# A change to a kernel

A Trainium2 kernel in raw Bass. Each change is traced through the code before it is run; then its result is given, and at the end why.

## The inputs

From the reference program:

~~~python
kernel_name = 'mk_recurrent_d2_jaxref_r8_4c1522'
~~~

The reference program's inputs, by name, type and shape:

~~~text
L0_attn_x: float32 [8, 512, 256]
L0_attn_Wq: float32 [256, 256]
L0_attn_Wk: float32 [64, 256]
L0_attn_Wv: float32 [64, 256]
L0_attn_Wo: float32 [256, 256]
L0_ffn_W1: float32 [1024, 256]
L0_ffn_W2: float32 [256, 1024]
L0_ffn_W3: float32 [1024, 256]
L1_attn_Wq: float32 [256, 256]
L1_attn_Wk: float32 [256, 256]
L1_attn_Wv: float32 [256, 256]
L1_attn_Wo: float32 [256, 256]
L1_attn_lambda_q1: float32 [8]
L1_attn_lambda_k1: float32 [8]
L1_attn_lambda_q2: float32 [8]
L1_attn_lambda_k2: float32 [8]
L1_attn_subln_weight: float32 [16]
L1_ffn_gate_w: float32 [8, 256]
L1_ffn_gate_bias: float32 [8]
L1_ffn_shared_gw: float32 [704, 256]
L1_ffn_shared_dw: float32 [256, 352]
L1_ffn_up_w: float32 [8, 352, 256]
L1_ffn_down_w: float32 [8, 256, 176]
~~~

## The kernel

This version passes the check below. Parts that the changes do not touch are left out, as marked.

~~~python
import math
from contextlib import ExitStack
import concourse.bass as bass
from concourse import mybir
F32 = mybir.dt.float32
F32R = mybir.dt.float32r
BF16 = mybir.dt.bfloat16
I32 = mybir.dt.int32
ALU = mybir.AluOpType
ACT = mybir.ActivationFunctionType
AX = mybir.AxisListType
P = 128
T = 512
NT = T // P
C = 256
KC = C // P
B = 8
G4 = 4
UNITS = (4, 8)
U0 = (0, UNITS[0])
U_ALL = sum(UNITS)
DH = (16, 8)
DV = 16
NV = (4, 16)
ROWS = (48, 32)
EXP_SCALE = (1.0 / math.sqrt(16), 1.0 / math.sqrt(8))
HT = (8, 14)
J_ALL = sum(HT)
SHARED_T = 3
NE = 8
EH = 176
EPS = 1e-5
LAMBDA_INIT = 0.8 - 0.6 * math.exp(-0.3 * 12)
BIG = 3.0e38
QK_MAX = 1.0e18
RSQRT_MAGIC = 1597463007.0
MROW = P - 1
PACKS = 11
SCORE_PACKS = [(0, g, 1) for g in (2, 3, 0, 1)] + [(1, g, 1) for g in (2, 3, 0, 1)] + [(2, 2, 2), (2, 0, 2), (3, 0, 4)]
BIAS_PACKS = {2: 1, 3: 2, 6: 3, 7: 4, 9: 5, 10: 6}
POOL_PACKS_TO = (2, 6, 9)
MAX_PACKS = [(3, g, 1) for g in range(4)] + [(2, g, 1) for g in range(4)] + [(1, 0, 2), (1, 2, 2), (0, 0, 4)]
PACKS_TO = (4, 8, 10, 11)
SLOPES = [float((2.0 ** -0.5) ** (h + 1)) for h in range(16)]
TILE_IN = {1: 2, 2: 4, 3: 6}
TILE_AFTER = {0: 1, 1: 3, 2: 5, 3: 7, 4: 14, 5: 15, 6: 16, 7: 17, 8: 18, 9: 19, 10: 20, 11: 21}
FRONT_TILES = (8, 9, 10, 11, 12, 13)
UP_SLOTS = 3
RINGS_AHEAD = (0, 1, 2)
UP_EARLY = 8
UP_INSIDE = 9
RMS_STEPS = 17
PROJ = [
# ... lines 54 to 56 left out
PASSES = ((0, 0), (0, 1), (1, 0))
UP_STEPS = KC * len(PASSES)
def layer_of(u):
    return 0 if u < UNITS[0] else 1
def q_slot(u):
    return (0, 1, 1, 0)[u] if u < UNITS[0] else u % 2
def k_slot(u):
    return u if u < UNITS[0] else u % 2
def q_rows(u):
    return 64 * (u // 2)
def last_of_layer(u):
    return u in (UNITS[0] - 1, U_ALL - 1)
def layer_tile(j):
    return (0, j) if j < HT[0] else (1, j - HT[0])
def gate_segments(n):
    r, out = P * n, []
    while r < P * n + P:
        e = r // EH
        m = min(EH * (e + 1), P * n + P) - r
        out.append((e, r - P * n, m))
        r += m
    return out
def gated_layers_kernel(nc, x_in, w0_qk, w0_v, w0_o, w_up, w0_down, w1_qk, w1_v, w1_o, w1_down,
                        w1_gate, gate_bias, lambdas, subln, c_ident, c_hadamard, c_dist, c_causal, out):
    with ExitStack() as ctx:
        def sb(name, shape, dt=F32):
            return ctx.enter_context(nc.sbuf_tensor(name, shape, dt))
        each_batch = {}
        batch = [0]
        def sem(name, each=0):
            s = ctx.enter_context(nc.semaphore(name))
            body_sems.append(s)
            each_batch[s.num] = each
            return s
        def so_far(s, n):
            return n + each_batch[s.num] * batch[0]
        def before(s, n):
            return n + each_batch[s.num] * (batch[0] - 1)
        def clear(sems):
            first, last = sems[0].num, sems[-1].num
            assert last - first + 1 == len(sems)
            nc.sync.sem_clear(range(first, last + 1))
        body_sems = []
        dram = lambda name, shape: nc.dram_tensor(name, shape, F32, kind="Internal").ap()
# ... lines 101 to 115 left out
        causal_bf = sb("causal_bf", [P, G4, P], BF16)
        mask_strip = sb("mask_strip", [P, T], BF16)
        dist = sb("dist", [P, T])
        minus_half = sb("minus_half", [P, 4])
# ... lines 120 to 149 left out
        bank = [ctx.enter_context(nc.psum_tensor(f"bank{i}", [P, 512], F32)) for i in range(8)]
        MX, SC, PV, MISC, FB = bank[0:2], bank[2:4], bank[4], bank[5], bank[6:8]
# ... lines 152 to 165 left out
        s_small = sem("constants_loaded")
        s_mask = sem("masks_ready")
        s_big = sem("other_weights_loaded")
        s_fw = sem("butterflies_done")
# ... lines 170 to 176 left out
        hadamard = tb[:, 0:P]
        causal_f = tb[:, P:2 * P]
        n_ustage = 4
        raw = [(slots[:, 0:2, :].rearrange("p a n -> p (a n)")[:, 0:640], wqk[0], w0_qk),
# ... lines 181 to 201 left out
        packs = (PACKS, PACKS * (U_ALL - 1))
        s_mp, s_mr, s_mT = two("max_scores_in_psum", packs), two("max_reduced", packs), two("max_transposed", turns)
        s_mc, s_mrow = two("max_copied", turns), two("max_row_loaded", (16, 16 * (U_ALL - 1)))
        s_ring = {u: sem(f"ring_of_unit_{u}_loaded", 32) for u in RINGS_AHEAD}
        s_ringn = [sem("ring_even_loaded", 16 * 5 * 4), sem("ring_odd_loaded", 16 * (2 + 5 * 4))]
# ... lines 207 to 240 left out
        def stage(i, part):
            return slots[:, 2 * i + part, :]
        def wait_images(eng, l, tiles):
            for i in range(tiles):
                eng.wait_ge(s_img[l][i], so_far(s_img[l][i], 32))
        def wait_images_before(eng):
            for s in s_img[0]:
                eng.wait_ge(s, before(s, 32))
        def mx(u):
            return (0, 0) if u == 0 else (1, u - 1)
        def third_apart(u):
            return UNITS[0] <= u < U_ALL - 1
        def probs_of(u, kt):
            if kt == 3:
                return probs[:, 1, :, 3 * P:T]
            if kt == 2 and third_apart(u):
                return xn[0][:]
            return probs[:, kt % 2, :, 0:T - P * kt]
        def readers_of_place(u, kt):
            if kt == 0:
                return 4 * (u - 1) + (1 if third_apart(u - 1) else 3)
            if kt == 2 and not third_apart(u):
                return 4 * u + 1
            return 4 * (u - 1) + kt + 1
        def wait_place(eng, u, kt):
            if readers_of_place(u, kt) > 0:
                eng.wait_ge(s_pv, so_far(s_pv, readers_of_place(u, kt)))
        def load_x(sp, t0):
            sp.dma_start(xin[:], x_in[t0, :].rearrange("(t p) c -> p t c", p=P)).then_inc(s_x, 16)
        def write_images(sp, l, tiles):
            for i in tiles:
                is_q, _, m, h0 = PROJ[l][i]
                d = DH[l]
                img = (q_img if is_q else k_img)[l][h0:h0 + m // d]
                sp.wait_ge(s_phi[l], so_far(s_phi[l], i + 1))
                high, low = (slice(0, 2), 2) if is_q else (slice(0, 3, 2), 1)
                rows = img.rearrange("h (d t) n -> (h d) t n", d=d)
                sp.dma_start(rows[:, high, :], stage(i, 0)[0:m, :].unsqueeze(1).to_broadcast([m, 2, T]))\
                    .then_inc(s_img[l][i], 16)
                sp.wait_ge(s_plo[l], so_far(s_plo[l], i + 1))
                sp.dma_start(rows[:, low, :], stage(i, 1)[0:m, :]).then_inc(s_img[l][i], 16)
        def ring_load(sp, u):
            l = layer_of(u)
            w = u - U0[l]
            s, ks = q_slot(u), k_slot(u)
# ... lines 286 to 299 left out
        def wait_ring(eng, u):
            if u == 0:
                eng.wait_ge(s_ring[0], so_far(s_ring[0], 32))
            elif u in RINGS_AHEAD:
                if batch[0]:
                    eng.wait_ge(s_ring[u], before(s_ring[u], 32))
            else:
                first = (4, 3)[u % 2]
                eng.wait_ge(s_ringn[u % 2], so_far(s_ringn[u % 2], 16 * sum(2 if layer_of(i) == 0 else 5 for i in range(first, u + 1, 2))))
        def max_row(sp, u):
            k, n = mx(u)
            sp.wait_ge(s_mc[k], so_far(s_mc[k], n + 1))
            sp.dma_start(qring[layer_of(u)][MROW:MROW + 1, q_slot(u), :, :].rearrange("a g (t n) -> a (g t) n", t=NT)
                         .bitcast(F32), mneg[:].bitcast(F32)).then_inc(s_mrow[k], 16)
        def up_load(sp, j, done=None):
            if j == UP_SLOTS and batch[0]:
                sp.wait_ge(s_ahead, before(s_ahead, 2))
            if j > UP_SLOTS:
                sp.wait_ge(s_u, so_far(s_u, j - UP_SLOTS))
            sp.dma_start(upring[:, j % UP_SLOTS].rearrange("p a h k n -> p (a h k n)").bitcast(F32), up_img[j])\
                .then_inc(done or s_up[j % UP_SLOTS], 16)
        def up_load_next(sp, j):
            if j == 0:
                sp.wait_ge(s_u, so_far(s_u, J_ALL - 1))
            sp.dma_start(upring[:, j].rearrange("p a h k n -> p (a h k n)").bitcast(F32), up_img[j]).then_inc(s_uppre[j], 16)
        def product(out_ap, a, b, part_a, part_b, first=0, count=KC * len(PASSES)):
            steps = [(k, pa, pb) for k in range(KC) for pa, pb in PASSES]
            for n in range(first, first + count):
                k, pa, pb = steps[n]
                last = nc.tensor.matmul(out_ap, part_a(a, pa, k), part_b(b, pb, k), start=(n == 0),
                                        stop=(n == len(steps) - 1))
            return last
        def pe_turn(pe, l, half):
            pe.wait_ge(s_xn[l], so_far(s_xn[l], half + 1))
            if half:
                pe.wait_ge(s_xnlo[l], so_far(s_xnlo[l], KC))
            for k in range(KC):
                for tt in (2 * half, 2 * half + 1):
                    last = nc.tensor.transpose(MX[k][:, tt * P:(tt + 1) * P], xn[l][:, tt, k * P:(k + 1) * P], ident[:])
            last.then_inc(s_xnTp[l], 1)
        def token_half(half):
            return slice(0, T) if half is None else slice(half * T // 2, (half + 1) * T // 2)
        def pe_project(pe, l, i, half=None):
            _, c0, m, _ = PROJ[l][i]
            cols = token_half(half)
            if l == 0 and i == 2:
                pe.wait_ge(s_pc[0], so_far(s_pc[0], 1))
            bk = [[MX[0], MX[1], MX[0]], [SC[0], SC[1], MX[0], MX[1]]][l][i]
            last = product(bk[0:m, cols], wqk[l], xnT[l], lambda w, p, k: w[:, p, k, c0:c0 + m],
                           lambda t, p, k: t[:, p, k, cols])
            if half != 0:
                last.then_inc(s_proj[l], 1)
        def pe_v(pe, l, tts=range(NT)):
            w = DV * NV[l]
            if l == 0:
                pe.wait_ge(s_pc[0], so_far(s_pc[0], 2))
            for tt in tts:
                o = MX[1][:, tt * w:(tt + 1) * w] if l == 0 else (PV, MISC)[tt // 2][:, (tt % 2) * w:(tt % 2 + 1) * w]
                last = product(o, xnT[l], wv[l], lambda t, p, k: t[:, p, k, tt * P:(tt + 1) * P],
                               lambda w_, p, k: w_[:, p, k, :])
            if tt == NT - 1:
                last.then_inc(s_vp[l], 1)
        def pe_max_pack(pe, u, i):
            l, s, ks = layer_of(u), q_slot(u), k_slot(u)
            k, done = mx(u)
            n = PACKS * done + i
            qt, g0, heads = MAX_PACKS[i]
            w = P * (qt + 1)
            if n >= 2:
                pe.wait_ge(s_mr[k], so_far(s_mr[k], n - 1))
            bk = MX[n % 2]
            for g in range(g0, g0 + heads):
                last = nc.tensor.matmul(bk[:, (g - g0) * w:(g - g0 + 1) * w], qring[l][0:MROW, s, g, qt * P:(qt + 1) * P],
                                        kring[l][0:MROW, ks, 0:w], start=True, stop=True)
            if l == 1 and heads == 1:
                last.then_inc(s_mp[k], 1)
                return
            diag = bk[:, 0:heads * w].rearrange("p (g n) -> p g n", g=heads)[:, :, qt * P:w]
            nc.tensor.matmul(diag, ident_bf[:], causal_bf[:, 0:heads, :], start=False, stop=True,
                             skip_group_check=True).then_inc(s_mp[k], 1)
        def pe_max_turn(pe, u):
            k, n = mx(u)
            pe.wait_ge(s_mr[k], so_far(s_mr[k], PACKS * (n + 1)))
            nc.tensor.transpose(MX[n % 2][0:G4 * NT, 0:P], nmax[:, u % 2].rearrange("p g t -> p (g t)"), ident[:])\
                .then_inc(s_mT[k], 1)
        def pe_score_pack(pe, u, i):
            l, s, ks = layer_of(u), q_slot(u), k_slot(u)
            n = PACKS * u + i
            kt, g0, heads = SCORE_PACKS[i]
            w = T - P * kt
            if n >= 2:
                of, j = divmod(n - 2, PACKS)
                if layer_of(of) == 0 and j in BIAS_PACKS:
                    pe.wait_ge(s_bs, so_far(s_bs, len(BIAS_PACKS) * of + BIAS_PACKS[j]))
                else:
                    pe.wait_ge(s_exp, so_far(s_exp, n - 1))
            if i == 0 and u:
                pe.wait_ge(s_mrow[1], so_far(s_mrow[1], 16 * u))
            if n < 2 and batch[0]:
                if i == 0:
                    pe.wait_ge(s_mrow[0], before(s_mrow[0], 16))
                pe.wait_ge(s_gx, before(s_gx, 4))
            nc.tensor.matmul(SC[n % 2][:, 0:heads * w].rearrange("p (g n) -> p g n", g=heads),
                             kring[l][:, ks, kt * P:(kt + 1) * P],
                             qring[l][:, s, g0:g0 + heads, kt * P:T], start=True, stop=True).then_inc(s_sc, 1)
        def pe_pv(pe, u, kt):
            l = layer_of(u)
            if l == 0:
                pe.wait_ge(s_exp, so_far(s_exp, PACKS * u + PACKS_TO[kt]))
                if kt < NT - 1:
                    pe.wait_ge(s_pm2, so_far(s_pm2, 3 * u + kt + 1))
            else:
                pe.wait_ge(s_pm, so_far(s_pm, 4 * (u - U0[1]) + kt + 1))
            if kt == 0 and u:
                pe.wait_ge(s_ot, so_far(s_ot, u))
            for g in range(G4):
                hv = u if l == 0 else 2 * (u - U0[1]) + g // 2
                last = nc.tensor.matmul(PV[32 * g:32 * g + DV + 1, kt * P:T], v[l][:, kt, hv, :],
                                        probs_of(u, kt)[:, g, :], start=(kt == 0),
                                        stop=(kt == NT - 1), skip_group_check=True)
            last.then_inc(s_pv, 1)
        def pe_out_turn(pe, u):
            pe.wait_ge(s_ot, so_far(s_ot, u + 1))
            if u:
                pe.wait_ge(s_on, so_far(s_on, u))
            for tt in range(NT):
                last = nc.tensor.transpose(MISC[:, tt * P:(tt + 1) * P], ot[:, tt * P:(tt + 1) * P], ident[:])
            last.then_inc(s_oTp, 1)
        def pe_up(pe, j, half, first=0, count=UP_STEPS, tokens=None):
            l, _ = layer_tile(j)
            cols = token_half(tokens)
            if first == 0 and tokens != 1:
                pe.wait_ge((s_gu, s_h)[half], so_far((s_gu, s_h)[half], j))
                if j == HT[0]:
                    pe.wait_ge(s_fo, so_far(s_fo, half + 1))
                if half == 0 and j >= UP_SLOTS:
                    pe.wait_ge(s_up[j % UP_SLOTS], so_far(s_up[j % UP_SLOTS], 16 * (j // UP_SLOTS)))
                elif half == 0 and batch[0]:
                    pe.wait_ge(s_uppre[j], before(s_uppre[j], 16))
            last = product(FB[half][:, cols], upring, xnT[l], lambda w, p, k: w[:, j % UP_SLOTS, p, half, k, :],
                           lambda t, p, k: t[:, p, k, cols], first, count)
            if first + count == UP_STEPS and tokens != 0:
                last.then_inc((s_g, s_u)[half], 1)
        def pe_up_ahead(pe, half, first=0, count=UP_STEPS):
            last = product(FB[half][:], upring, xnT[0], lambda w, p, k: w[:, 0, p, half, k, :],
                           lambda t, p, k: t[:, p, k, :], first, count)
            if first + count == UP_STEPS:
                last.then_inc(s_ahead, 1)
        def pe_up_between(pe, j, i, halves=2, packs=PACKS):
            for n in range(UP_STEPS * halves * i // packs, UP_STEPS * halves * (i + 1) // packs):
                pe_up(pe, j + n // (2 * UP_STEPS), n // UP_STEPS % 2, n % UP_STEPS, 1)
        def pe_router(pe, tts):
            for tt in tts:
                last = product(MX[1][:, tt * NE:(tt + 1) * NE], xnT[1], wgate,
                               lambda t, p, k: t[:, p, k, tt * P:(tt + 1) * P], lambda w, p, k: w[:, p, k, :])
            if tt == NT - 1:
                last.then_inc(s_rp, 1)
        def pe_down(pe, l, tt, part=None):
            js = range(HT[l]) if part is None else part
            for j in js:
                if tt == 0 and j == 0:
                    pe.wait_ge(s_gu, so_far(s_gu, (HT[0], J_ALL)[l]))
                    pe.wait_ge(s_h, so_far(s_h, (HT[0], J_ALL)[l] - 1))
                    if l == 1:
                        pe.wait_ge(s_hw, so_far(s_hw, HT[1] - SHARED_T - 1))
                if tt == 0 and j == HT[l] - 1:
                    pe.wait_ge(s_h, so_far(s_h, (HT[0], J_ALL)[l]))
                    if l == 1:
                        pe.wait_ge(s_hw, so_far(s_hw, HT[1] - SHARED_T))
                last = nc.tensor.matmul(FB[tt // 2][:, (tt % 2) * C:(tt % 2 + 1) * C], hbuf[:, j, tt * P:(tt + 1) * P],
                                        wdown[l][:, j, :], start=(j == 0), stop=(j == HT[l] - 1))
            if tt % 2 and js[-1] == HT[l] - 1:
                last.then_inc(s_dn, 1)
        def pe_o_turn(pe, l):
            pe.wait_ge(s_on, so_far(s_on, (UNITS[0], U_ALL)[l]))
            if l == 1:
                pe.wait_ge(s_rm, so_far(s_rm, RMS_STEPS))
            for k in range(KC):
                for tt in range(NT):
                    last = nc.tensor.transpose((PV, MISC)[k][:, tt * P:(tt + 1) * P], o_sb[l][:, tt, k * P:(k + 1) * P],
                                               ident[:])
                last.then_inc(s_oTt, 1)
        def pe_attention_out(pe, l, half):
            pe.wait_ge(s_oTs, so_far(s_oTs, 2 * (l + 1)))
            for tt in (2 * half, 2 * half + 1):
                for k in range(KC):
                    last = nc.tensor.matmul(SC[half][:, (tt % 2) * C:(tt % 2 + 1) * C], oT[:, k, tt * P:(tt + 1) * P],
                                            wo[l][:, k, :], start=(k == 0), stop=(k == KC - 1))
            last.then_inc(s_so, 1)
        def act_turn(act, l, half):
            for k in range(KC):
                act.wait_ge(s_xnTp[l], so_far(s_xnTp[l], half + 1))
                nc.scalar.copy(xnT[l][:, 0, k, half * 256:half * 256 + 256],
                               MX[k][:, half * 256:half * 256 + 256]).then_inc(s_xnhi[l], 1)
        def act_project(act, l, i):
            m = PROJ[l][i][2]
            act.wait_ge(s_pc[l], so_far(s_pc[l], i + 1))
            nc.scalar.copy(stage(i, 0)[0:m, :].bitcast(F32R), stage(i, 1)[0:m, :]).then_inc(s_phi[l], 1)
        def act_v(act, l):
            act.wait_ge(s_vp[l], so_far(s_vp[l], 1))
            if l == 0:
                last = nc.scalar.copy(v[0][:, :, :, 0:DV], MX[1][:, 0:256].rearrange("p (t h d) -> p t h d", t=NT, h=4))
            else:
                for i in range(2):
                    last = nc.scalar.copy(v[1][:, 2 * i:2 * i + 2, :, 0:DV],
                                          (PV, MISC)[i][:].rearrange("p (t h d) -> p t h d", t=2, h=16))
            last.then_inc(s_v[l], 1)
        def act_strips(act, u):
            for g in (2, 3):
                last = nc.scalar.activation(estrip[:, u % 2, g - 2, :], dist[:], ACT.Exp, scale=-SLOPES[4 * u + g])
            last.then_inc(s_es if u else s_es0, 1)
        def act_max_copy(act, u):
            k, n = mx(u)
            act.wait_ge(s_mT[k], so_far(s_mT[k], n + 1))
            if n:
                act.wait_ge(s_mrow[1], so_far(s_mrow[1], 16 * n))
            elif k and batch[0]:
                act.wait_ge(s_mrow[0], before(s_mrow[0], 16))
            nc.scalar.activation(mneg[:], MX[n % 2][0:G4 * NT, 0:P], ACT.Copy,
                                 scale=(1.0, -1.0)[layer_of(u)]).then_inc(s_mc[k], 1)
        def act_exps(act, u, i):
            n = PACKS * u + i
            kt, g0, heads = SCORE_PACKS[i]
            w = T - P * kt
            pr = probs_of(u, kt)[:, g0:g0 + heads, :]
            scores = SC[n % 2][:, 0:heads * w].rearrange("p (g n) -> p g n", g=heads)
            scale = EXP_SCALE[layer_of(u)]
            biased = layer_of(u) == 0 and i in BIAS_PACKS
            if not biased:
                act.wait_ge(s_sc, so_far(s_sc, n + 1))
                wait_place(act, u, kt)
            if u == U0[1] and i == 0:
                wait_images(act, 1, 4)
            if u == 0 and i == 0 and batch[0]:
                wait_images_before(act)
            if biased:
                act.wait_ge(s_bs, so_far(s_bs, len(BIAS_PACKS) * u + BIAS_PACKS[i]))
            nc.scalar.activation(pr, pr if biased else scores, ACT.Exp, scale=scale).then_inc(s_exp, 1)
        def act_tanh(act, j):
            if j:
                act.wait_ge(s_g, so_far(s_g, j))
                act.wait_ge(s_gu, so_far(s_gu, j))
            elif batch[0]:
                act.wait_ge(s_ahead, before(s_ahead, 1))
            if j == HT[0]:
                act.wait_ge(s_fo, so_far(s_fo, 2))
            nc.scalar.activation(tb[:], FB[0][:], ACT.Tanh, scale=0.5).then_inc(s_t, 1)
        def act_tanh_down(act, l, half):
            act.wait_ge(s_dn, so_far(s_dn, 2 * l + half + 1))
            act.wait_ge(s_gu, so_far(s_gu, (HT[0], J_ALL)[l]))
            if half:
                act.wait_ge(s_fo, so_far(s_fo, 2 * l + half))
            nc.scalar.activation(tb[:], FB[half][:], ACT.Tanh, scale=0.5).then_inc(s_t, 1)
        def act_pv_copy(act, u):
            act.wait_ge(s_pv, so_far(s_pv, 4 * (u + 1)))
            if u:
                act.wait_ge(s_oTp, so_far(s_oTp, u))
            nc.scalar.copy(ot[:], PV[:]).then_inc(s_ot, 1)
        def act_o_turn(act, l):
            for k in range(KC):
                act.wait_ge(s_oTt, so_far(s_oTt, 2 * l + k + 1))
                nc.scalar.copy(oT[:, k, :], (PV, MISC)[k][:]).then_inc(s_oTs, 1)
        def dve_norm(dve, l, half):
            dve_stats(dve, l, half)
            dve_apply(dve, l, half)
        def dve_stats(dve, l, half):
            src = (xin, x)[l]
            for tt in (2 * half, 2 * half + 1):
                nc.vector.bn_stats(stats[:, tt, :], src[:, tt, :]).then_inc(s_stat[l], 1)
            dve.wait_ge(s_stat[l], so_far(s_stat[l], 2 * half + 2))
            for tt in (2 * half, 2 * half + 1):
                nc.vector.bn_aggr(mv[:, tt, :], stats[:, tt, :]).then_inc(s_aggr[l], 1)
        def dve_apply(dve, l, half):
            src = (xin, x)[l]
            dve.wait_ge(s_rstd[l], so_far(s_rstd[l], half + 1))
            for tt in (2 * half, 2 * half + 1):
                last = nc.vector.tensor_scalar(xn[l][:, tt, :], src[:, tt, :], mv[:, tt, 0:1], rstd[:, tt:tt + 1],
                                               ALU.subtract, ALU.mult)
            last.then_inc(s_xn[l], 1)
        def pool_norm(pool, l, half):
            tts = slice(2 * half, 2 * half + 2)
            pool.wait_ge(s_aggr[l], so_far(s_aggr[l], 2 * half + 2))
            nc.gpsimd.tensor_scalar(rstd[:, tts], mv[:, tts, 1], EPS, None, ALU.add).then_inc(s_veps[l], 1)
            pool.wait_ge(s_veps[l], so_far(s_veps[l], half + 1))
            nc.gpsimd.tensor_tensor(rstd[:, tts], rstd[:, tts], minus_half[:, 0:2], ALU.pow).then_inc(s_rstd[l], 1)
        def dve_turn(dve, l, half):
            for k in range(KC):
                dve.wait_ge(s_xnhi[l], so_far(s_xnhi[l], 2 * half + k + 1))
                cols = slice(half * 256, half * 256 + 256)
                nc.vector.tensor_tensor(xnT[l][:, 1, k, cols], MX[k][:, cols], xnT[l][:, 0, k, cols].bitcast(F32),
                                        ALU.subtract).then_inc(s_xnlo[l], 1)
        def dve_project(dve, l, i):
            m = PROJ[l][i][2]
            bk = [[MX[0], MX[1], MX[0]], [SC[0], SC[1], MX[0], MX[1]]][l][i]
            dve.wait_ge(s_proj[l], so_far(s_proj[l], i + 1))
            if l == 1:
                nc.vector.tensor_scalar(stage(i, 1)[0:m, :], bk[0:m, :], QK_MAX, -QK_MAX, ALU.min,
                                        ALU.max).then_inc(s_pc[1], 1)
            else:
                nc.vector.tensor_copy(stage(i, 1)[0:m, :], bk[0:m, :]).then_inc(s_pc[0], 1)
        def project_low(engine, eng, l, i):
            m = PROJ[l][i][2]
            eng.wait_ge(s_phi[l], so_far(s_phi[l], i + 1))
            engine.tensor_tensor(stage(i, 1)[0:m, :].bitcast(F32R), stage(i, 1)[0:m, :], stage(i, 0)[0:m, :],
                                 ALU.subtract).then_inc(s_plo[l], 1)
        def dve_maxima(dve, u, i):
            qt, g0, heads = MAX_PACKS[i]
            w = P * (qt + 1)
            k, done = mx(u)
            n = PACKS * done + i
            dve.wait_ge(s_mp[k], so_far(s_mp[k], n + 1))
            if i == 0 and done >= 2:
                dve.wait_ge(s_mT[1], so_far(s_mT[1], done - 1))
            if i == 0 and k == 1 and done < 2 and batch[0]:
                turned = (s_mT[1], s_mT[0])[done]
                dve.wait_ge(turned, before(turned, turns[1 - done]))
            l = layer_of(u)
            if l == 1 and heads == 1:
                scores = MX[n % 2][:, 0:w]
                nc.vector.tensor_tensor_reduce(scores, scores, mask_strip[:, T - w:T], 1.0, -BIG, ALU.add, ALU.max,
                                               nmax[:, u % 2, g0, qt:qt + 1]).then_inc(s_mr[k], 1)
                return
            nc.vector.tensor_reduce(nmax[:, u % 2, g0:g0 + heads, qt],
                                    MX[n % 2][:, 0:heads * w].rearrange("p (g n) -> p g n", g=heads),
                                    AX.X, ALU.max, negate=(l == 0)).then_inc(s_mr[k], 1)
        def dve_bias(dve, u, i):
            n = PACKS * u + i
            kt, g0, _ = SCORE_PACKS[i]
            w = T - P * kt
            dve.wait_ge(s_sc, so_far(s_sc, n + 1))
            if n == min(BIAS_PACKS) and batch[0]:
                wait_images_before(dve)
            wait_place(dve, u, kt)
            heads = ((0, 1), range(G4))[kt // 3] if kt > 1 else (g0,)
            for g in heads:
                last = nc.vector.scalar_tensor_tensor(probs_of(u, kt)[:, g, :], dist[:, 0:w],
                                                      -SLOPES[4 * u + g] / EXP_SCALE[0],
                                                      SC[n % 2][:, (g - g0) * w:(g - g0 + 1) * w], ALU.mult, ALU.add)
            last.then_inc(s_bs, 1)
        def pool_distances(pool, u, kt):
            w = T - P * kt
            pool.wait_ge(s_exp, so_far(s_exp, PACKS * u + POOL_PACKS_TO[kt]))
            if u:
                pool.wait_ge(s_es, so_far(s_es, u))
            elif batch[0]:
                pool.wait_ge(s_es0, before(s_es0, 1))
            pr = probs_of(u, kt)[:, 2:4, :]
            nc.gpsimd.affine_select(pr[:, :, 0:P], pr[:, :, 0:P], [[0, 2], [1, P]], ALU.is_ge, 0.0, base=0,
                                    channel_multiplier=-1).then_inc(s_pc2, 1)
            pool.wait_ge(s_pc2, so_far(s_pc2, 3 * u + kt + 1))
            nc.gpsimd.tensor_tensor(pr[:, :, 0:w], pr[:, :, 0:w], estrip[:, u % 2, :, 0:w], ALU.mult).then_inc(s_pm2, 1)
        def dve_gate_half(dve, j):
            dve.wait_ge(s_t, so_far(s_t, j + 1 + (2 if j >= HT[0] else 0)))
            nc.vector.scalar_tensor_tensor(hbuf[:, layer_tile(j)[1], :], tb[:], 1.0, FB[0][:], ALU.add,
                                           ALU.mult).then_inc(s_gu, 1)
        def dve_linear_half(dve, j):
            if j:
                dve.wait_ge(s_u, so_far(s_u, j))
            elif batch[0]:
                dve.wait_ge(s_ahead, before(s_ahead, 2))
            dve.wait_ge(s_gu, so_far(s_gu, j + 1))
            h = hbuf[:, layer_tile(j)[1], :]
            nc.vector.scalar_tensor_tensor(h, h, 0.5, FB[1][:], ALU.mult, ALU.mult).then_inc(s_h, 1)
        def dve_down_half(dve, l, half):
            dve.wait_ge(s_t, so_far(s_t, (HT[0], J_ALL + 2)[l] + half + 1))
            nc.vector.scalar_tensor_tensor(fo[:, 2 * half:2 * half + 2, :].rearrange("p t c -> p (t c)"), tb[:], 1.0,
                                           FB[half][:], ALU.add, ALU.mult).then_inc(s_fo, 1)
        def dve_normalise(dve, u):
            l = layer_of(u)
            dve.wait_ge(s_oTp, so_far(s_oTp, u + 1))
            m = MISC[:].rearrange("p (a c) -> p a c", c=32)
            if u:
                dve.wait_ge(s_on, so_far(s_on, u))
            nc.vector.reciprocal(rden[:], m[:, :, DV]).then_inc(s_rd, 1)
            dve.wait_ge(s_rd, so_far(s_rd, u + 1))
            if l == 0:
                o = o_sb[0][:, :, 64 * u:64 * u + 64].rearrange("p t (g d) -> p t g d", g=G4)
            else:
                w = u - U0[1]
                o = on[:, :, 4 * w:4 * w + 4, :]
            nc.vector.tensor_tensor(
                o, MISC[:].rearrange("p (t g c) -> p t g c", t=NT, g=G4)[:, :, :, 0:DV],
                rden[:].rearrange("p (t g) -> p t g", t=NT).unsqueeze(3).to_broadcast([P, NT, G4, DV]),
                ALU.mult).then_inc(s_on, 1)
        def dve_router(dve):
            sc, scb, top, two_, w, rep = (rt[:, i] for i in range(6))
            dve.wait_ge(s_rsg, so_far(s_rsg, 1))
            nc.vector.tensor_scalar(sc, sc, 1.0, 0.5, ALU.add, ALU.mult).then_inc(s_rtk, 1)
            dve.wait_ge(s_rtk, so_far(s_rtk, 1))
            nc.vector.tensor_tensor(scb, sc, bias_e[:].unsqueeze(1).to_broadcast([P, NT, NE]), ALU.add).then_inc(s_rtk, 1)
            dve.wait_ge(s_rtk, so_far(s_rtk, 2))
            for tt in range(NT):
                last = nc.vector.max(top[:, tt, :], scb[:, tt, :])
            last.then_inc(s_rtk, 1)
            dve.wait_ge(s_rtk, so_far(s_rtk, 3))
            nc.vector.tensor_copy(two_[:, :, 0:2], top[:, :, 0:2]).then_inc(s_rtk, 1)
            dve.wait_ge(s_rtk, so_far(s_rtk, 4))
            for tt in range(NT):
                last = nc.vector.match_replace(rep[:, tt, :], two_[:, tt, :], scb[:, tt, :], -BIG)
# ... lines 699 to 701 left out
            dve.wait_ge(s_rtk, so_far(s_rtk, 6))
            nc.vector.tensor_reduce(rs[:], w, AX.X, ALU.add).then_inc(s_rtk, 1)
            dve.wait_ge(s_rtk, so_far(s_rtk, 7))
            nc.vector.reciprocal(rs[:], rs[:]).then_inc(s_rtk, 1)
            dve.wait_ge(s_rtk, so_far(s_rtk, 8))
            nc.vector.tensor_tensor(w, w, rs[:].unsqueeze(2).to_broadcast([P, NT, NE]), ALU.mult).then_inc(s_rtk, 1)
        def dve_rms(dve, more_batches=True):
# ... lines 709 to 713 left out
            def step(instruction):
                nonlocal n
                n += 1
                instruction.then_inc(s_rm, 1)
                dve.wait_ge(s_rm, so_far(s_rm, n))
# ... lines 719 to 722 left out
            step(nc.vector.tensor_tensor(sq, o3, o3, ALU.mult))
            step(nc.vector.tensor_reduce(ms, sq, AX.X, ALU.add))
            step(nc.vector.tensor_scalar(ms, ms, 1.0 / DV, EPS, ALU.mult, ALU.add))
            step(nc.vector.tensor_scalar(sh.bitcast(I32), ms.bitcast(I32), 1, None, ALU.arith_shift_right))
# ... lines 727 to 734 left out
        def dve_update_x(dve, l, half):
            dve.wait_ge(s_so, so_far(s_so, 2 * l + half + 1))
            dve.wait_ge(s_fo, so_far(s_fo, 2 * l + half + 1))
            tts = slice(2 * half, 2 * half + 2)
            f = fo[:, tts, :].rearrange("p t c -> p (t c)")
            nc.vector.scalar_tensor_tensor(f, SC[half][:], 0.5, f, ALU.mult, ALU.mult).then_inc(s_gx, 1)
            dve.wait_ge(s_gx, so_far(s_gx, 2 * l + half + 1))
            if l == 0 and half == 0 and batch[0]:
                dve.wait_ge(s_out, before(s_out, 32))
            nc.vector.tensor_tensor(x[:, tts, :], (xin, x)[l][:, tts, :], fo[:, tts, :], ALU.add).then_inc(s_xr, 1)
            dve.wait_ge(s_xr, so_far(s_xr, 2 * l + half + 1))
        def act_up_high(act, t):
            s = t % n_ustage
            act.wait_ge(s_uin[s], so_far(s_uin[s], 16 * (t // n_ustage + 1)))
            nc.scalar.copy(hbuf[:, 2 * s, :].bitcast(F32R), hbuf[:, 2 * s + 1, :]).then_inc(s_uhi, 1)
        def dve_up_low(dve, t):
            s = t % n_ustage
            dve.wait_ge(s_uhi, so_far(s_uhi, t + 1))
            nc.vector.tensor_tensor(hbuf[:, 2 * s + 1, :].bitcast(F32R), hbuf[:, 2 * s + 1, :], hbuf[:, 2 * s, :],
                                    ALU.subtract).then_inc(s_ulo, 1)
        with nc.Block() as block:
            @block.sync
            def _(sp):
                load_x(sp, slice(0, T))
                small = ((ident[:], c_ident), (hadamard, c_hadamard), (causal_f, c_causal), (dist[:], c_dist),
                         (bias_e[:], gate_bias.partition_broadcast(P)),
                         (lam_in[:].rearrange("p a b -> p (a b)"), lambdas.partition_broadcast(P)),
# ... lines 762 to 817 left out
            def _(pe):
                pe.wait_ge(s_small, so_far(s_small, 16 * 7))
                for half in (0, 1):
                    pe_turn(pe, 0, half)
                pe.wait_ge(s_xnlo[0], so_far(s_xnlo[0], 2 * KC))
                pe.wait_ge(s_rlo, so_far(s_rlo, len(raw)))
                for i in range(3):
                    pe_project(pe, 0, i)
                pe_v(pe, 0)
                wait_ring(pe, 0)
                pe.wait_ge(s_v[0], so_far(s_v[0], 1))
                pe.wait_ge(s_mask, so_far(s_mask, 2))
                for i in range(PACKS):
                    pe_max_pack(pe, 0, i)
                pe_max_turn(pe, 0)
                pe.wait_ge(s_uppre[0], so_far(s_uppre[0], 16))
                for half in (0, 1):
                    pe_up_ahead(pe, half)
                nc.tensor.matmul(PV[:], zero_t[:, 0, 0:P], zero_t[:, 0, :], start=True, stop=True)
                pe.wait_ge(s_fw, so_far(s_fw, 14))
                for t in range(HT[0]):
                    if t >= 2:
                        pe.wait_ge(s_hade, so_far(s_hade, t - 1))
                    nc.tensor.matmul(SC[t % 2][:, 0:C], hadamard, tmp8[:, t, :], start=True, stop=True).then_inc(s_had, 1)
            @block.scalar
            def _(act):
                act.wait_ge(s_raw, so_far(s_raw, 16 * len(raw)))
                for stage_, w, _ in raw:
                    nc.scalar.copy(w[:, 0].rearrange("p k n -> p (k n)"), stage_).then_inc(s_rhi, 1)
                act_turn(act, 0, 0)
                act_up_high(act, 0)
                act_turn(act, 0, 1)
                act_up_high(act, 1)
                for i in range(3):
                    act_project(act, 0, i)
                    act_up_high(act, 2 + i)
                act.wait_ge(s_v0, so_far(s_v0, 1))
                act_v(act, 0)
                act_strips(act, 0)
                for t in range(5, UP_EARLY):
                    act_up_high(act, t)
                act_max_copy(act, 0)
                for t in range(UP_EARLY, J_ALL):
                    act_up_high(act, t)
                    if t == UP_EARLY + 2:
                        act.wait_ge(s_lam, so_far(s_lam, 3))
                        nc.scalar.activation(lam[:, 2:4], lam[:, 0:2], ACT.Exp).then_inc(s_lamx, 1)
                for t in range(HT[0]):
                    act.wait_ge(s_had, so_far(s_had, t + 1))
                    nc.scalar.copy(wdown[0][:, t, :], SC[t % 2][:, 0:C]).then_inc(s_hade, 1)
            @block.vector
            def _(dve):
                nc.vector.memset(zero_t, 0.0)
                nc.vector.memset(ones_row, 1.0)
                nc.vector.memset(minus_half[:], -0.5).then_inc(s_zero, 1)
                nc.vector.memset(v[0][:].rearrange("p t h d -> p (t h d)"), 1.0).then_inc(s_v0, 1)
                dve.wait_ge(s_x, so_far(s_x, 16))
                for half in (0, 1):
                    dve_norm(dve, 0, half)
                dve.wait_ge(s_raw, so_far(s_raw, 16 * len(raw)))
                for i, (stage_, w, _) in enumerate(raw):
                    dve.wait_ge(s_rhi, so_far(s_rhi, i + 1))
                    nc.vector.tensor_tensor(w[:, 1].rearrange("p k n -> p (k n)"), stage_,
                                            w[:, 0].rearrange("p k n -> p (k n)").bitcast(F32),
                                            ALU.subtract).then_inc(s_rlo, 1)
                dve_turn(dve, 0, 0)
                dve_up_low(dve, 0)
                dve_turn(dve, 0, 1)
                dve_up_low(dve, 1)
                for i in range(3):
                    dve_project(dve, 0, i)
                    project_low(nc.vector, dve, 0, i)
                    dve_up_low(dve, 2 + i)
                dve.wait_ge(s_small, so_far(s_small, 16 * 7))
                nc.vector.tensor_copy(ident_bf[:], ident[:]).then_inc(s_mask, 1)
                nc.vector.tensor_copy(causal_bf[:], causal_f.unsqueeze(1).to_broadcast([P, G4, P])).then_inc(s_mask, 1)
                nc.vector.memset(mask_strip[:, 0:T - P], 0.0)
                nc.vector.tensor_copy(mask_strip[:, T - P:T], causal_f)
                for i in range(PACKS):
                    dve_maxima(dve, 0, i)
                    if i % 3 == 2:
                        dve_up_low(dve, 5 + i // 3)
                for t in range(UP_EARLY, J_ALL):
                    dve_up_low(dve, t)
                    if t == UP_EARLY:
                        for i in (0, 1):
                            nc.vector.tensor_tensor(lam_in[:, 2 * i, :], lam_in[:, 2 * i, :], lam_in[:, 2 * i + 1, :],
                                                    ALU.mult).then_inc(s_lam, 1)
                        dve.wait_ge(s_lam, so_far(s_lam, 2))
                        nc.vector.tensor_reduce(lam[:, 0:2], lam_in[:, 0:4:2, :], AX.X, ALU.add).then_inc(s_lam, 1)
                    if t == UP_EARLY + 3:
                        dve.wait_ge(s_wd, so_far(s_wd, 16))
                        src, dst = wdown[0][:], tmp8
                        n = 0
                        for b in (1, 2, 4):
                            for i in range(0, HT[0], 2 * b):
                                lo, hi = slice(i, i + b), slice(i + b, i + 2 * b)
                                nc.vector.tensor_tensor(dst[:, lo, :], src[:, lo, :], src[:, hi, :],
                                                        ALU.add).then_inc(s_fw, 1)
                                nc.vector.tensor_tensor(dst[:, hi, :], src[:, lo, :], src[:, hi, :],
                                                        ALU.subtract).then_inc(s_fw, 1)
                                n += 2
                            dve.wait_ge(s_fw, so_far(s_fw, n))
                            src, dst = dst, src
                    if t == UP_EARLY + 6:
                        nc.vector.memset(qring[1][:].rearrange("p a g n -> p (a g n)").bitcast(F32), 0.0)
                    if t == UP_EARLY + 9:
                        nc.vector.memset(v[1][:].rearrange("p t h d -> p (t h d)"), 1.0)
                        nc.vector.memset(rt[:].rearrange("p a t e -> p (a t e)"), BIG)
                dve.wait_ge(s_lamx, so_far(s_lamx, 1))
                nc.vector.tensor_tensor(lam[:, 4:5], lam[:, 3:4], lam[:, 2:3], ALU.subtract).then_inc(s_lam, 1)
                dve.wait_ge(s_lam, so_far(s_lam, 4))
                nc.vector.tensor_scalar(lam[:, 5:6], lam[:, 4:5], -LAMBDA_INIT, None, ALU.add)
                nc.vector.tensor_scalar(gln[:], gln[:], 1.0 - LAMBDA_INIT, None, ALU.mult)
        nc.gpsimd.dma_reset()
        nc.all_engine_barrier()
        clear(setup_sems + body_sems)
        nc.all_engine_barrier()
        with nc.Block() as block:
            def sp_batch(sp, b, more_batches):
                def rest_of_unit(u):
                    j = TILE_AFTER[u]
                    if j + 2 < J_ALL:
                        up_load(sp, j + 2)
                    if not last_of_layer(u) and not last_of_layer(u + 1):
                        sp.wait_ge(s_sc, so_far(s_sc, PACKS * (u + 1)))
                        ring_load(sp, u + 2)
                    if not last_of_layer(u):
                        max_row(sp, u + 1)
                up_load(sp, UP_SLOTS)
                loads_after_row = {1: (4,), 2: (5, 6), 3: (7, 8)}
                for u in range(1, UNITS[0]):
                    max_row(sp, u)
                    sp.wait_ge(s_mrow[1], so_far(s_mrow[1], 16 * u))
                    if u == 1:
                        ring_load(sp, UNITS[0] - 1)
                    for j in loads_after_row[u]:
                        up_load(sp, j)
                up_load(sp, FRONT_TILES[0] + 1)
                up_load(sp, FRONT_TILES[0] + 2)
                write_images(sp, 1, (0, 1))
                ring_load(sp, UNITS[0])
                write_images(sp, 1, (2, 3))
                ring_load(sp, UNITS[0] + 1)
                max_row(sp, UNITS[0])
                if more_batches:
                    load_x(sp, slice((b + 1) * T, (b + 2) * T))
                for u in range(UNITS[0], U_ALL):
                    rest_of_unit(u)
                if more_batches:
                    write_images(sp, 0, (0, 1))
                    ring_load(sp, 0)
# ... lines 970 to 982 left out
            def _(sp):
                for b in range(B):
                    batch[0] = b
                    sp_batch(sp, b, b + 1 < B)
                sp.wait_ge(s_out, so_far(s_out, 32))
            def pe_batch(pe, b, more_batches):
                def unit(u):
# ... lines 990 to 994 left out
                    for i in range(PACKS):
# ... lines 996 to 1006 left out
                        if i == 3 and u not in U0 and not at_end:
                            pe_out_turn(pe, u - 1)
                        if i == (7, 5)[layer_of(u)] and not at_end:
                            pe_pv(pe, u, 0)
                        if u == U_ALL - 1 and i in (5, 8) and more_batches:
# ... lines 1012 to 1123 left out
            def _(pe):
                for b in range(B):
                    batch[0] = b
                    pe_batch(pe, b, b + 1 < B)
            def act_batch(act, b, more_batches):
# ... lines 1129 to 1165 left out
                nc.scalar.activation(rt[:, 0].rearrange("p t e -> p (t e)"), MX[1][:, 0:NT * NE], ACT.Tanh,
                                     scale=0.5).then_inc(s_rsg, 1)
                act_v(act, 1)
                act_tanh(act, FRONT_TILES[0])
# ... lines 1170 to 1201 left out
            def _(act):
                for b in range(B):
                    batch[0] = b
                    act_batch(act, b, b + 1 < B)
            def dve_batch(dve, b, more_batches):
                def unit(u):
                    more = not last_of_layer(u)
                    late = layer_of(u) == 0
                    for i in range(PACKS):
                        if late and i in BIAS_PACKS and i < PACKS - 1:
# ... lines 1212 to 1302 left out
            def _(dve):
                for b in range(B):
                    batch[0] = b
                    dve_batch(dve, b, b + 1 < B)
            def weigh(pool, j):
                n = j - HT[0] - SHARED_T
                if n < 0:
                    return
                pool.wait_ge(s_h, so_far(s_h, j + 1))
                pool.wait_ge(s_gr[n % 2], so_far(s_gr[n % 2], 16 * sum(len(gate_segments(m)) for m in range(n % 2, n + 1, 2))))
                h = hbuf[:, j - HT[0], :]
                nc.gpsimd.tensor_tensor(h, h, gring[:, n % 2, :], ALU.mult).then_inc(s_hw, 1)
            def gate_load(pool, j):
                n = j - HT[0] - SHARED_T
                if n < 0 or j >= J_ALL:
                    return
                if n >= 2:
                    pool.wait_ge(s_hw, so_far(s_hw, n - 1))
                for e, r, m in gate_segments(n):
                    nc.gpsimd.dma_start(gring[r:r + m, n % 2, :],
                                        gate_img[e].partition_broadcast(m)).then_inc(s_gr[n % 2], 16)
# ... lines 1324 to 1362 left out
            def _(pool):
                for b in range(B):
                    batch[0] = b
                    pool_batch(pool, b, b + 1 < B)
# ... lines 1367 to 1370 left out
def kernel(**inputs):
# ... lines 1372 to 1375 left out
    def chunks(w):
        return np.ascontiguousarray(w.T.reshape(KC, P, -1).transpose(1, 0, 2))
    def up_tiles(gate, lin):
        both = np.stack([gate, lin]).reshape(2, -1, P, KC, P)
        return both.transpose(1, 4, 0, 3, 2).reshape(-1, P, 2 * KC * P)
    def down_tiles(w):
        return np.ascontiguousarray(w.T.reshape(-1, P, C).transpose(1, 0, 2))
# ... lines 1383 to 1416 left out
    args = [nc.dram_tensor("in_" + n, v.shape, mybir.dt.from_np(v.dtype), kind="ExternalInput").ap()
            for n, v in arrays.items()]
    out = nc.dram_tensor("out", (B * T, C), F32, kind="ExternalOutput").ap()
# ... lines 1420 to 1423 left out
~~~

## The check

Each version is built for the chip and then run in the instruction-level simulator with its race detector on. The run must end, and the outputs must be finite and agree with the reference within bounds. A version can fail by a data race, a semaphore race, a deadlock, NaN or inf, wrong values, a read of memory that it has not written, or a refusal by the build. The simulator fills memory that was never written with NaN and refuses most reads of bytes that still belong to an earlier tile.

## Change 1, to the kernel above

~~~diff
--- before.py
+++ after.py
@@ -371,7 +371,7 @@
             for g in range(g0, g0 + heads):
                 last = nc.tensor.matmul(bk[:, (g - g0) * w:(g - g0 + 1) * w], qring[l][0:MROW, s, g, qt * P:(qt + 1) * P],
                                         kring[l][0:MROW, ks, 0:w], start=True, stop=True)
-            if l == 1 and heads == 1:
+            if heads == 1:
                 last.then_inc(s_mp[k], 1)
                 return
             diag = bk[:, 0:heads * w].rearrange("p (g n) -> p g n", g=heads)[:, :, qt * P:w]
@@ -516,7 +516,7 @@
             elif k and batch[0]:
                 act.wait_ge(s_mrow[0], before(s_mrow[0], 16))
             nc.scalar.activation(mneg[:], MX[n % 2][0:G4 * NT, 0:P], ACT.Copy,
-                                 scale=(1.0, -1.0)[layer_of(u)]).then_inc(s_mc[k], 1)
+                                 scale=-1.0).then_inc(s_mc[k], 1)
         def act_exps(act, u, i):
             n = PACKS * u + i
             kt, g0, heads = SCORE_PACKS[i]
@@ -613,15 +613,14 @@
             if i == 0 and k == 1 and done < 2 and batch[0]:
                 turned = (s_mT[1], s_mT[0])[done]
                 dve.wait_ge(turned, before(turned, turns[1 - done]))
-            l = layer_of(u)
-            if l == 1 and heads == 1:
+            if heads == 1:
                 scores = MX[n % 2][:, 0:w]
                 nc.vector.tensor_tensor_reduce(scores, scores, mask_strip[:, T - w:T], 1.0, -BIG, ALU.add, ALU.max,
                                                nmax[:, u % 2, g0, qt:qt + 1]).then_inc(s_mr[k], 1)
                 return
             nc.vector.tensor_reduce(nmax[:, u % 2, g0:g0 + heads, qt],
                                     MX[n % 2][:, 0:heads * w].rearrange("p (g n) -> p g n", g=heads),
-                                    AX.X, ALU.max, negate=(l == 0)).then_inc(s_mr[k], 1)
+                                    AX.X, ALU.max).then_inc(s_mr[k], 1)
         def dve_bias(dve, u, i):
             n = PACKS * u + i
             kt, g0, _ = SCORE_PACKS[i]
@@ -891,8 +890,9 @@
                 dve.wait_ge(s_small, so_far(s_small, 16 * 7))
                 nc.vector.tensor_copy(ident_bf[:], ident[:]).then_inc(s_mask, 1)
                 nc.vector.tensor_copy(causal_bf[:], causal_f.unsqueeze(1).to_broadcast([P, G4, P])).then_inc(s_mask, 1)
-                nc.vector.memset(mask_strip[:, 0:T - P], 0.0)
-                nc.vector.tensor_copy(mask_strip[:, T - P:T], causal_f)
+                nc.vector.memset(mask_strip[:, 0:T - P], 0.0).then_inc(s_mask, 1)
+                nc.vector.tensor_copy(mask_strip[:, T - P:T], causal_f).then_inc(s_mask, 1)
+                dve.wait_ge(s_mask, so_far(s_mask, 4))
                 for i in range(PACKS):
                     dve_maxima(dve, 0, i)
                     if i % 3 == 2:
~~~

### Trace

1. The diff by hunk.
 - `pe_max_pack`: the early exit changes from `l == 1 and heads == 1` to `heads == 1`. Layer 0 one-head packs lose the `ident_bf`/`causal_bf` matmul into MX, and `s_mp[k]` is raised by the score matmul.
 - `act_max_copy`: the scale into `mneg` is -1.0 for both layers.
 - `dve_maxima`: layer 0 one-head packs use `tensor_tensor_reduce` in place in MX, with `mask_strip`, into one column of `nmax`. `negate` is gone from the other packs.
 - Vector setup: the two `mask_strip` writes each raise `s_mask` (total 4), and a wait for 4 precedes the first `dve_maxima`.

2. Do the PE and DVE branches agree on each pack? `MAX_PACKS` entries 0 to 3 are (3, g, 1), 4 to 7 are (2, g, 1), then (1, 0, 2), (1, 2, 2), (0, 0, 4). Packs 0 to 7 have one head in both functions: PE leaves the mask out and DVE adds it. Packs 8 to 10 go on to `diag` and the plain reduce. PE raises `s_mp[k]` once per pack on either path, and DVE raises `s_mr[k]` once. `s_mp` and `s_mr` therefore still reach 11 for unit 0, which `pe_max_turn` awaits as `PACKS * (n + 1)`.

3. Is the added mask the same one? Pack 0: w = 512, strip columns 0:512, zeros in 0:384 and causal in 384:512. The old `diag` was columns `qt * P:w` = 384:512. Pack 4: w = 384, strip 128:512, so 256 zeros and then causal, against old `diag` 256:384. The old term was identity transposed times `causal_bf`, which is the bf16 causal block with queries on partitions. `mask_strip` is BF16 too, filled from the same `causal_f`. The values match, the diagonal block is aligned, and the mask is applied exactly once.

4. Signs. Formerly layer 0 stored the negated max and copied it with 1.0. Now packs 0 to 7 store the max through `ALU.max`, packs 8 to 10 store the max without `negate`, and the copy multiplies by -1.0. All 16 columns for unit 0 are positive-sense maxima: (g, 3) and (g, 2) from one-head packs, (g, 1) from packs 8 and 9, (g, 0) from pack 10. After the transpose, `mneg` holds -max for every row. Layer 1 already had max and -1.0. No printed line of layer 0 reads `nmax` except the transpose, so no stale negated use shows. Negation is exact, so any rounding on the way into `mneg` keeps its magnitude.

5. Who writes `mask_strip` before the setup read? The setup DVE order is `ident_bf` (1), `causal_bf` (2), memset (3), `tensor_copy` of `causal_f` (4), then `dve.wait_ge(s_mask, so_far(s_mask, 4))`. `so_far` adds nothing at batch 0. The Trainium skill warns that the DRAIN does not make a same-engine read after write safe, so this wait matters. Every increment sits on its producer, and four increments are all there are, so value 4 means that both strip writes have landed. `causal_f` was loaded before, under `s_small` at 112. The wait hangs on nothing from another engine that is not already awaited, so no cycle arises.

6. Can PE's `pe.wait_ge(s_mask, so_far(s_mask, 2))` now be met by increments 3 and 4 while 1 or 2 is outstanding? All four come from VectorE instructions on one queue, which the Trainium skill describes as strict FIFO with a pipeline flush between operations. Completions therefore follow that order, and a count of 2 means the two bf16 copies. The same shape, one engine raising and another waiting on intermediate values, appears at `s_pc[0]` with waits 1 and 2 while a third increment follows. The semaphore is cleared, if at all, between `all_engine_barrier` calls, after all four have landed. The printed body has no `s_mask` wait. The suspicion of a semaphore race closes.

7. The new in-place PSUM write. For pack n, DVE reads and writes `MX[n % 2][:, 0:w]` after `s_mp[k] >= n + 1`. PE's next write to that bank is pack n + 2, which awaits `s_mr[k] >= n + 1`. For n = 2: the wait is 1, so pack 0's DVE write is complete. For n = 5: the wait is 4, covering pack 3. For n = 10: the wait is 9, covering pack 8. While DVE is on one bank, PE may be on the other, so no bank collision occurs. The transpose waits for all 11, then uses MX[0] for unit 0.

8. Unit 1 has k = 1, n = 0 and 1, with no `s_mr` wait. Could its matmul meet unit 0's new writes? Every unit 0 write is finished before `pe_max_turn(0)`, which precedes it: in batch 0 setup and a barrier stand between. In later batches part of the order of `pe_batch` is left out, but the diff alters no wait. The DVE write completes with the same `s_mr` increment the former read did, so orderings built on completion cover both. Within layer 0, unit 1 pack 0 is n = 0 in MX[0] and unit 2 pack 0 is n = 11 in MX[1]; the latter waits for 10, that is, pack index 9, the last user of MX[1].

9. Does DVE overwrite bytes in MX that belong to others? It writes exactly 0:w, which PE's single matmul filled with `start=True`. It is 512 columns at most, one bank. The whole range has been written, so nothing unwritten is read.

10. Operand legality. The input and output in PSUM are FP32, 4 bytes, so the narrow-write rule is respected. Only one tensor input is in PSUM; the other is bf16 SBUF. The accumulator output is `nmax[:, u % 2, g0, qt:qt + 1]`, one column per partition, as for layer 1. On PE, the single matmul has `start=True, stop=True`, a closed group. ScalarE with Copy and an immediate -1.0 is plain scale and copy.

11. `nmax` reuse. Unit 2 overwrites half 0; the layer-independent `if i == 0 and done >= 2` covers u = 3 onward. For u = 2 in batch 0, done = 1, unit 0's transpose finished in setup behind the barrier. In a later batch `turned = s_mT[0]` is awaited. These waits sit above the changed branch and still run.

12. Range. The score plus a mask of at most bf16 range is the sum PSUM formed before; the initial -BIG is finite and every row has its diagonal key unmasked. The maximum is unchanged, so the exponents are too.

13. Left out in part: `pe_batch`, `dve_batch`, `act_batch`. The printed helpers fix the counts; nothing is assumed from those bodies. The riskiest new access is setup pack 0's read of `mask_strip`, closed by the wait for 4. The next is the in-place MX write, closed by `s_mr[k]` at n - 1. No fault was found, and a pass is expected.

Verdict before the run: it passes the check (chance of passing: 93 in 100).

### Result

The version passed the check. It also gave the right result on a Trainium2 chip.

## Why change 1 passed

A near version failed with a data race:

~~~text
RaceCondition: Single-core race (core 0)
READ(mask_strip) without proper synchronization with prior op WRITE(mask_strip) which is DVE instruction #39, but this READ is only synchronized with DVE instructions through #38.
Prior Instruction I-527 : DVE Memset out=[dt.uint32@mask_strip_set:[[256, 128], [1, 192]]] mode=Const constant=0 
[cut]
~~~

From that version to this one:

~~~diff
--- before.py
+++ after.py
@@ -891,6 +891,7 @@
                 nc.vector.tensor_copy(ident_bf[:], ident[:]).then_inc(s_mask, 1)
                 nc.vector.tensor_copy(causal_bf[:], causal_f.unsqueeze(1).to_broadcast([P, G4, P])).then_inc(s_mask, 1)
-                nc.vector.memset(mask_strip[:, 0:T - P], 0.0)
-                nc.vector.tensor_copy(mask_strip[:, T - P:T], causal_f)
+                nc.vector.memset(mask_strip[:, 0:T - P], 0.0).then_inc(s_mask, 1)
+                nc.vector.tensor_copy(mask_strip[:, T - P:T], causal_f).then_inc(s_mask, 1)
+                dve.wait_ge(s_mask, so_far(s_mask, 4))
                 for i in range(PACKS):
                     dve_maxima(dve, 0, i)
~~~

The weakest place is the first read of `mask_strip` in setup. In the starting kernel only layer 1 read the strip, after the setup block and `nc.all_engine_barrier()`, so its two writes needed no increment. The change makes `dve_maxima(dve, 0, i)` read it in setup, on the engine that has just written it. The near version left both writes without an increment. Its message names the memset, DVE instruction #39, and says that the read is synchronised only through #38. The printed shape, 192 uint32 per partition, is the 384 bf16 of `mask_strip[:, 0:T - P]`. The known bound #38 is likely the `causal_bf` copy: PE waits for `s_mask` at 2, and DVE then waits for PE's `s_mp`. The `causal_f` copy into the strip was equally uncovered, though the message does not name it.

Here each strip write raises `s_mask`, and `dve.wait_ge(s_mask, so_far(s_mask, 4))` needs all four increments. The deciding rule comes from the message and a skill page: queue order and the DRAIN do not make a same-engine read after write safe. The near version on a chip: not run.

The arithmetic holds as well: one-head packs add the same bf16 mask on DVE, the other packs keep the `diag` matmul, and the lost `negate` is made up by `scale=-1.0`.

The trace in hindsight. The forecast was right. Step 5 decided it: four increments, each on its producer, and a wait for 4 before the first read, resting on the DRAIN warning. The near version's message confirms that this is the access at risk. The recount agrees: the sign covers packs 0 to 7 and 8 to 10, pack 2 waits for 1, pack 10 for 9, unit 2's first pack is n = 11 and waits for 10. The pass settles for the checker the doubt of step 6, PE's wait for 2 beside increments 3 and 4, and the in-place MX write of steps 7 and 9; the chip gave the right result too. Step 8 leaned partly on the left-out `pe_batch` for later batches.

To carry over. When a change moves a buffer's first read from behind a barrier into the block that writes it, check that every write is covered by an increment that the reader waits for or, on one engine, by an explicit drain.
